# A change to a kernel

A Trainium2 kernel in raw Bass. Each change is traced through the code before it is run; then its result is given, and at the end why.

## The inputs

From the reference program:

~~~python
kernel_name = 'mk_recurrent_d1_jaxref_r8_1667d9'
~~~

The reference program's inputs, by name, type and shape:

~~~text
L0_attn_hidden_states: float32 [2, 1024, 256]
L0_attn_in_proj_w: float32 [1344, 256]
L0_attn_conv_w: float32 [768, 4]
L0_attn_conv_b: float32 [768]
L0_attn_dt_bias: float32 [64]
L0_attn_A_log: float32 [64]
L0_attn_D: float32 [64]
L0_attn_norm_w: float32 [512]
L0_attn_out_proj_w: float32 [256, 512]
L0_ffn_router_w: float32 [256, 8]
L0_ffn_gate_w: float32 [8, 256, 512]
L0_ffn_up_w: float32 [8, 256, 512]
L0_ffn_down_w: float32 [8, 512, 256]
~~~

## The kernel

This version passes the check below. Parts that the changes do not touch are left out, as marked.

~~~python
from contextlib import ExitStack
import concourse.bass as bass
import numpy as np
from concourse import mybir
FP32 = mybir.dt.float32
I32 = mybir.dt.int32
U32 = mybir.dt.uint32
ALU = mybir.AluOpType
ACT = mybir.ActivationFunctionType
AX = mybir.AxisListType
P = 128
BATCH, SEQ, DM = 2, 1024, 256
DIN, HEADS, HD, NST, KC = 512, 64, 8, 128, 4
EXPERTS, DFF = 8, 512
EPS = 1e-5
TOK = BATCH * SEQ
TILES = TOK // P
TB = SEQ // P
GT = 4
GROUPS = TILES // GT
GW = GT * P
QB = TB // GT
DK = DM // P
HB = DIN // P
XB = HB + 2
LEVELS = 7
SUF, NEXT = LEVELS - 1, LEVELS
SLOTS = NEXT + 1
XSLOTS = SUF + 1
KF = DFF // P
NT = TILES + EXPERTS - 1
WE = DK * DFF * 2 + KF * DM
RW = HEADS + EXPERTS
XW = DM + 2
OW = DM + 1
ZW = OW + DM
FXN = 4
RING_A, RING_D = 3, 5
C_ID, C_SUM, C_ONE, C_TRI, C_SHIFT = 0, 1, SLOTS + 1, SLOTS + 2, SLOTS + 3
C_MASK = C_SHIFT + 1
C_REACH = C_MASK + LEVELS - 1
N_CONST = C_REACH + 4
V_BIAS, V_ALOG, V_D = 0, HEADS, 2 * HEADS
LOG1P_DEGREE = 8
FACTORS = LOG1P_DEGREE // 2
# ... lines 46 to 59 left out
def log1p_factors():
    cheb = np.polynomial.chebyshev.Chebyshev.interpolate(
        lambda u: np.log1p(u) / u, LOG1P_DEGREE, domain=[0, 1])
    lead = cheb.convert(kind=np.polynomial.Polynomial, domain=[0, 1], window=[0, 1]).coef[-1]
    roots = [r for r in cheb.roots() if r.imag > 0]
    assert len(roots) == FACTORS and lead > 0
    return [(s ** 0.5, -s ** 0.5 * r.real, s * r.imag ** 2)
            for r, s in zip(roots, [lead] + [1.0] * (FACTORS - 1))]
BLOCKS = HB + XB
CUT = [0, 2, 5, 8]
CHUNKS = {"rank": (1, 0), "conv": (0, 1), "flush": (0, 0), "pair": (3, 0), "head": (1, 1), "norm": (0, 0),
          "mid": (0, 5), "turn": (2, 0), "tail": (1, 0)}
ORDER = [*range(HB, BLOCKS), *range(HB)]
# ... lines 73 to 91 left out
def schedule():
    first = [("conv", 0, i) for i in ORDER]
    steps = first[:3] + [("rank", 0, 0)] + first[3:] + [("flush", 0, ORDER[-1]), ("pair", 0, 0), ("head", 0, 0),
                                                        ("turn", 0, 0)]
    for b in range(BATCH):
        steps += steps_of(b * TB, b == BATCH - 1)
    out, place, a, d = [], {}, 3 * GROUPS, 0
    for kind, t, i in steps:
        place[kind, t, i] = (a, d)
        out.append((kind, t, i, a, d))
        a, d = a + CHUNKS[kind][0], d + CHUNKS[kind][1]
    return out, place, a, d
def mixer_moe_kernel(nc, x_in, w_main, w_dr, conv_c, head_v, norm_c, w_out, w_gate, w_up, w_down,
                     consts, out):
    STEPS, AT, A_END, D_END = schedule()
    FIRST = STEPS.index(("pair", 0, 0, *AT["pair", 0, 0]))
    A_P1 = 3 * GROUPS
    FACTOR = [tuple(float(v) for v in f) for f in log1p_factors()]
    x_dram = x_in.rearrange("(t p) d -> p t d", p=P)
    xs_dram = nc.dram_tensor("x_by_expert", [NT * P, XW], FP32).ap()
    z_dram = nc.dram_tensor("final_rows", [TOK + 2, DM], FP32).ap()
    o_dram = nc.dram_tensor("mixer_rows", [TOK + 2, ZW], FP32).ap()
    xs_tiles = xs_dram.rearrange("(t p) d -> p t d", p=P)
    o_tiles = o_dram[0:TOK, :].rearrange("(t p) d -> p t d", p=P)
    with ExitStack() as ctx:
        def sb(name, cols, dt=FP32):
            return ctx.enter_context(nc.sbuf_tensor(name, [P, cols], dt))
        def sem(name):
            return ctx.enter_context(nc.semaphore(name))
        CONST = sb("CONST", N_CONST * P)[:, :].rearrange("p (m t) -> p m t", m=N_CONST)
        W_MAIN = sb("W_MAIN", DK * 2 * (DIN + P))[:, :].rearrange("p (k n) -> p k n", k=DK)
        W_DR = sb("W_DR", DK * RW)[:, :].rearrange("p (k n) -> p k n", k=DK)
        CONVC = sb("CONVC", XB * 5)[:, :].rearrange("p (b j) -> p b j", j=5)
        HEADV = sb("HEADV", 3 * HEADS)
        DPART = sb("DPART", 1)
        NORMC = sb("NORMC", HB)
        W_OUT = sb("W_OUT", HB * DM)[:, :].rearrange("p (b n) -> p b n", b=HB)
        DT = sb("DT", TILES * HEADS)
        DA = sb("DA", TILES * HEADS)
        PROB = sb("PROB", TILES)
        POS = sb("POS", TILES, U32)
        EXPERT_OF = sb("EXPERT_OF", NT + 1, I32)
        MHALF = sb("MHALF", TILES)
        EA = sb("EA", HEADS)
        ZERO = sb("ZERO", XW)[:, :]
        ARENA_COLS = 41740
        ARENA = sb("ARENA", ARENA_COLS)
        EARLY = 4
        WEXP_FLAT = ARENA[:, FXN * XW:FXN * XW + EXPERTS * WE]
        WEXP = WEXP_FLAT.rearrange("p (e c) -> p e c", e=EXPERTS)
        place = [0]
        def part(cols):
            at = place[0]
            place[0] += cols
            assert place[0] <= ARENA_COLS, place[0]
            return ARENA[:, at:at + cols]
        XNT = part(DK * TOK).rearrange("p (k t) -> p k t", k=DK)
        HIST = part(XB * (KC - 1)).rearrange("p (b j) -> p b j", b=XB)
        CARRY = part(XB * (KC - 1)).rearrange("p (b j) -> p b j", b=XB)
        CTERM = part(XB * (KC - 1)).rearrange("p (b j) -> p b j", b=XB)
        XBC, GATE = [], []
        for _ in range(2):
# ... lines 154 to 158 left out
        XS = [part(XSLOTS * DIN).rearrange("p (l c) -> p l c", l=XSLOTS) for _ in range(2)]
        E = part(SLOTS * P).rearrange("p (l c h) -> p l c h", l=SLOTS, c=2)
        ETOT = [part(P).rearrange("p (c h) -> p c h", c=2) for _ in range(2)]
        E2 = [part(XSLOTS * HEADS).rearrange("p (l h) -> p l h", l=XSLOTS) for _ in range(2)]
        GM = [part((LEVELS - 1) * P).rearrange("p (l t) -> p l t", l=LEVELS - 1) for _ in range(2)]
        GD = [part(2) for _ in range(2)]
        GJUNK = part(2 * P)
        W0 = [part(P) for _ in range(2)]
        W1 = [part(P) for _ in range(2)]
        ET = [part(DIN) for _ in range(2)]
        ETN = [part(P) for _ in range(2)]
        ETS = [part(P) for _ in range(2)]
        DAR = [part(4 * HEADS).rearrange("p (c r h) -> p c r h", c=2, r=2) for _ in range(2)]
        Y = [part(DIN).rearrange("p (b t) -> p b t", b=HB) for _ in range(2)]
        PR = part(DIN // 2)
        HG = [part(DIN).rearrange("p (b t) -> p b t", b=HB) for _ in range(2)]
        SQ = [part(DIN).rearrange("p (b t) -> p b t", b=HB) for _ in range(2)]
        S = part(DIN)
        S1 = part(DIN)
        BT = [part(P) for _ in range(2)]
        XT = [part(DIN) for _ in range(2)]
        O = [part(OW) for _ in range(2)]
        ZERO1 = part(XW)
        SPP = part(GT * HEADS)
        SPQ = part(FACTORS * GT * HEADS).rearrange("p (f c) -> p f c", f=FACTORS)
        SPB = part(FACTORS)
        place[0] = conv_end
        X = part(TILES * XW).rearrange("p (t d) -> p t d", d=XW)
        XN = X
        XNS = [part(GT * DM).rearrange("p (c d) -> p c d", c=GT) for _ in range(2)]
        XTS = [part(GT * DM).rearrange("p (c k t) -> p c k t", c=GT, k=DK) for _ in range(2)]
        STATS = part(TILES * 6).rearrange("p (t s) -> p t s", t=TILES)
        MV = part(TILES * 2).rearrange("p (t s) -> p t s", t=TILES)
        VE = part(TILES)
        RS = part(TILES)
        DTR = part(TILES * RW)
        TE = TILES * EXPERTS
        SIG, R1, R2, HOT, RANK, TOTS = (part(TE) for _ in range(6))
        CUM = [part(TE), part(TE)]
        IOTA, IOTAF = part(EXPERTS), part(EXPERTS)
        IOTAT, IOTATF = part(NT * EXPERTS), part(NT * EXPERTS)
        FIRST_OF = part(TILES)
        CNTI, CNTS = part(EXPERTS).bitcast(I32), part(EXPERTS).bitcast(I32)
        CNTF, BASE128 = part(EXPERTS), part(EXPERTS)
        ENDS = [part(EXPERTS), part(EXPERTS)]
        LE = part(NT * EXPERTS)
        EXF = part(NT)
        POSF = part(TILES)
        IOTAK = part(TILES)
        place[0] = 0
        FX = [part(XW) for _ in range(FXN)]
        place[0] = FXN * XW + EXPERTS * WE
        FXT = [part(DM).rearrange("p (k t) -> p k t", k=DK) for _ in range(2)]
        FT = [part(DFF) for _ in range(2)]
        FG = [part(DFF) for _ in range(2)]
        FH = [part(DFF) for _ in range(2)]
        FHT = [part(DFF).rearrange("p (k t) -> p k t", k=KF) for _ in range(2)]
        TZ = [part(DM) for _ in range(2)]
        FY = [part(DM) for _ in range(2)]
        TOKENS = part(NT).bitcast(U32)
        ZG = [part(ZW) for _ in range(FXN)]
        RV = [part(1) for _ in range(FXN)]
        RN = [part(1) for _ in range(FXN)]
        GATED = [part(DM) for _ in range(2)]
        PROD = [part(DM) for _ in range(2)]
        BANKS = [ctx.enter_context(nc.psum_tensor(f"BANK{i}", [P, 512], FP32)) for i in range(RING_A + RING_D)]
        BA, BD = BANKS[:RING_A], BANKS[RING_A:]
        def sems(names):
            return [sem(n) for n in names.split()]
        a_written, a_moved, d_written, d_moved = sems("a_written a_moved d_written d_moved")
# ... lines 229 to 240 left out
        gd_ready, w0_ready, w1_ready, hg_ready, sq_made, p_chain, y_chain = sems(
            "gd_ready w0_ready w1_ready hg_ready sq_made p_chain y_chain")
        o_stored = sems("o_stored0 o_stored1")
        expert_loaded = [sem(f"expert_loaded{e}") for e in range(EXPERTS)]
        experts_in = sem("experts_in")
        fx_loaded = [sem(f"fx_loaded{i}") for i in range(FXN)]
        fxt_full, fxt_ready, fg_full, fu_full, ft_ready, fa_ready, fh_ready, fht_full, fht_ready, fy_full = sems(
            "fxt_full fxt_ready fg_full fu_full ft_ready fa_ready fh_ready fht_full fht_ready fy_full")
        tz_ready, fy_ready, token_kept, prod_made, z_made = sems("tz_ready fy_ready token_kept prod_made z_made")
        rows_made, rn_var, rn_ready, z_stored = sems("rows_made rn_var rn_ready z_stored")
        zg_loaded = [sem(f"zg_loaded{i}") for i in range(FXN)]
        z_scattered = sems("z_scattered0 z_scattered1")
        block = ctx.enter_context(nc.Block())
        SP_OPS = FACTORS + 1
        def ident():
            return CONST[:, C_ID, :]
        def odd(ap, lev):
            m = 1 << lev
            if len(ap.shape) == 2:
                return ap.rearrange("p (q o m) -> p q o m", o=2, m=m)[:, :, 1, :]
            return ap.rearrange("p b (q o m) -> p b q o m", o=2, m=m)[:, :, :, 1, :]
        BX, BG, BU, BH = ([BANKS[i], BANKS[4 + i]] for i in range(4))
        Z_CHUNKS = (LEVELS - 1) // 2
        OFF, NEW = Z_CHUNKS, Z_CHUNKS + 1
        def bank_of_a(n):
            return BA[n % RING_A]
        def bank_of_d(n):
            return BD[n % RING_D]
        def a_of(kind, t, j=0):
            return AT[kind, t, 0][0] + j + 1
        def d_of(kind, t, j=0):
            return AT[kind, t, 0][1] + j + 1
        def conv_of(q, i):
            return AT["conv", q, i][1] + 1
        def before(q, i):
            n = ORDER.index(i)
            return None if n == 0 or (q > 0 and n in CUT) else ORDER[n - 1]
        def nth_acc(q, i):
            return q * XB + i - HB + 1
        def nth_tanh(q, i):
            return q * BLOCKS + ORDER.index(i) + 1
        def cols_of(t):
            return slice((t % GT) * P, (t % GT + 1) * P)
        def heads_of(ap, t, n=1):
            return ap[:, t * HEADS:(t + n) * HEADS]
        def load_expert(e):
            signal = expert_loaded[e]
            nc.sync.dma_start(WEXP[:, e, 0:DK * DFF].rearrange("p (k n) -> p k n", k=DK),
                            w_gate[e].rearrange("(k p) n -> p k n", p=P)).then_inc(signal, 16)
            nc.sync.dma_start(WEXP[:, e, DK * DFF:2 * DK * DFF].rearrange("p (k n) -> p k n", k=DK),
                            w_up[e].rearrange("(k p) n -> p k n", p=P)).then_inc(signal, 16)
            nc.sync.dma_start(WEXP[:, e, 2 * DK * DFF:].rearrange("p (k n) -> p k n", k=KF),
                            w_down[e].rearrange("(k p) n -> p k n", p=P)).then_inc(signal, 16)
        @block.sync
        def _(sp):
            consts_dram = consts.rearrange("p (m t) -> p m t", m=N_CONST)
            for g in range(GROUPS):
                if g == 1:
                    sp.dma_start(CONST[:, 0:C_SUM, :], consts_dram[:, 0:C_SUM, :]).then_inc(ident_in, 16)
                    sp.dma_start(W_DR, w_dr.rearrange("(k p) n -> p k n", p=P)).then_inc(ident_in, 16)
                sp.dma_start(X[:, g * GT:(g + 1) * GT, 0:DM],
                             x_dram[:, g * GT:(g + 1) * GT, :]).then_inc(x_loaded[g], 16)
            sp.dma_start(CONST[:, C_SUM:, :], consts_dram[:, C_SUM:, :]).then_inc(consts_in, 16)
            sp.dma_start(HEADV[:, :], head_v[0:1, :].to_broadcast([P, 3 * HEADS])).then_inc(consts_in, 16)
            for r in range(2):
                sp.dma_start(DPART[r * HEADS:(r + 1) * HEADS, :],
                             head_v[:, V_D:V_D + HEADS].rearrange("o h -> h o")).then_inc(consts_in, 16)
            sp.dma_start(CONVC, conv_c.rearrange("p (b j) -> p b j", j=KC + 1)).then_inc(consts_in, 16)
            sp.dma_start(NORMC[:, :], norm_c).then_inc(consts_in, 16)
            sp.dma_start(W_OUT, w_out.rearrange("(b p) n -> p b n", p=P)).then_inc(consts_in, 16)
            sp.dma_start(W_MAIN, w_main.rearrange("(k p) n -> p k n", p=P)).then_inc(w_loaded, 16)
            sp.wait_ge(zero_made, 1)
            for par, unused in enumerate((ZERO, ZERO1)):
                n = (NT + 1 - par) // 2
                sp.dma_start(xs_tiles[:, par::2, :], unused.unsqueeze(1).to_broadcast([P, n, XW])).then_inc(slots_zeroed, 16)
            sp.dma_start(o_dram[0:TOK, OW:ZW], x_in).then_inc(rows_made, 16)
            sp.dma_start(o_dram[TOK:TOK + 2, 0:OW], ZERO[0:2, 0:OW]).then_inc(rows_made, 16)
            sp.dma_start(o_dram[TOK:TOK + 2, OW:ZW], ZERO[0:2, 0:DM]).then_inc(rows_made, 16)
            for t in range(TILES):
                sp.wait_ge(a_moved, a_of("tail", t))
                sp.dma_start(o_tiles[:, t:t + 1, 0:OW], O[t % 2].unsqueeze(1)).then_inc(o_stored[t % 2], 16)
                if t == TB + GT:
                    sp.wait_ge(hg_ready, TB + GT)
                    sp.wait_ge(scattered, 16 * TILES)
                    for k in range(FXN):
                        sp.dma_start(FX[k].unsqueeze(1), xs_tiles[:, k:k + 1, :]).then_inc(fx_loaded[k], 16)
                    for e in range(EARLY):
                        load_expert(e)
            def count_expert(e):
                sp.wait_ge(expert_loaded[e], 3 * 16)
                sp.sem_inc(experts_in, 1)
            for e in range(EARLY):
                count_expert(e)
            for par in range(2):
                sp.wait_ge(o_stored[par], 16 * (TILES // 2))
            for e in range(EARLY, EXPERTS):
                load_expert(e)
            for e in range(EARLY, EXPERTS):
                count_expert(e)
            def load_x(k, slot):
                sp.wait_ge(fh_ready, k - (FXN - 1))
                sp.dma_start(FX[slot].unsqueeze(1), xs_tiles[:, bass.ds(k, 1), :]).then_inc(fx_loaded[slot], 16)
            with sp.Fori(1, NT // FXN) as i:
                for slot in range(FXN):
                    load_x(i * FXN + slot, slot)
            for k in range(NT // FXN * FXN, NT):
                load_x(k, k % FXN)
            for par in range(2):
                sp.wait_ge(z_scattered[par], 16 * ((NT + 1 - par) // 2))
            rows = TOK // GROUPS
            for g in range(GROUPS):
                sp.dma_start(out[g * rows:(g + 1) * rows, :], z_dram[g * rows:(g + 1) * rows, :]).then_inc(z_stored, 16)
            sp.wait_ge(z_stored, 16 * GROUPS)
        @block.gpsimd
        def _(pool):
# ... lines 356 to 359 left out
            nc.gpsimd.memset(ZERO1[:, DM:DM + 1], float(TOK + 1))
            nc.gpsimd.memset(ZERO1[:, DM + 1:XW], 0.0).then_inc(zero_made, 1)
            nc.gpsimd.memset(MHALF[:, :], -0.5)
            for f in range(FACTORS):
# ... lines 364 to 378 left out
            for t in range(TILES):
                pool.indirect_dma_start(
                    out=xs_dram, out_offset=bass.IndirectOffsetOnAxis(ap=POS[:, t:t + 1], axis=0),
                    in_=XN[:, t, :], in_offset=None).then_inc(scattered, 16)
            pool.wait_ge(scattered, 16 * TILES)
            pool.wait_ge(da_ready, 1)
            def sources(t):
# ... lines 386 to 389 left out
                nc.gpsimd.tensor_tensor(
                    out=E2[par], in0=E[:, 0:XSLOTS, par, :],
                    in1=heads_of(DT, t).unsqueeze(1).to_broadcast([P, XSLOTS, HEADS]), op=ALU.mult).then_inc(e2_ready, 1)
                pool.wait_ge(e2_ready, t + 1)
                pool.wait_ge(a_moved, a_of("head", t))
                for slot in range(XSLOTS):
# ... lines 396 to 398 left out
                    nc.gpsimd.tensor_tensor(
                        out=XS[par][:, slot, :].rearrange("p (a h) -> p a h", a=HD),
                        in0=E2[par][:, slot, :].unsqueeze(1).to_broadcast([P, HD, HEADS]),
                        in1=XT[par].rearrange("p (a h) -> p a h", a=HD), op=ALU.mult).then_inc(x_scaled, 1)
            def pool_step(kind, t, i, a, d):
                par = t % 2
                if kind == "head" and t == 0:
                    sources(0)
                if kind == "mid":
                    q, u = t // GT, t % TB
                    pool.wait_ge(a_moved, a_of("turn", t, 1))
                    if t > 1:
                        pool.wait_ge(hg_ready, t - 1)
                    nc.gpsimd.tensor_tensor(
                        out=Y[par], in0=XBC[q % 2][:, 0:HB, cols_of(t)],
                        in1=ETS[par].unsqueeze(1).to_broadcast([P, HB, P]), op=ALU.mult).then_inc(y0_ready, 1)
                    if t > 0:
                        pool.wait_ge(d_moved, d_of("mid", t - 1, NEW))
# ... lines 417 to 432 left out
            def gather_rows(k):
                pool.wait_ge(token_kept, k + 1)
                if k >= FXN:
                    pool.wait_ge(z_made, k - FXN + 1)
                pool.indirect_dma_start(
                    out=ZG[k % FXN], out_offset=None, in_=o_dram,
                    in_offset=bass.IndirectOffsetOnAxis(ap=TOKENS[:, k:k + 1], axis=0)).then_inc(zg_loaded[k % FXN], 16)
            def inverse_norm(k):
                pool.wait_ge(rn_var, k + 1)
                nc.gpsimd.tensor_tensor(out=RN[k % FXN], in0=RV[k % FXN], in1=MHALF[:, 0:1],
                                        op=ALU.pow).then_inc(rn_ready, 1)
            def scatter_z(k):
                pool.wait_ge(z_made, k + 1)
                pool.indirect_dma_start(
                    out=z_dram, out_offset=bass.IndirectOffsetOnAxis(ap=TOKENS[:, k:k + 1], axis=0),
                    in_=FY[k % 2], in_offset=None).then_inc(z_scattered[k % 2], 16)
# ... lines 449 to 456 left out
        def _(act):
# ... lines 458 to 481 left out
            def conv_tanh(q, i):
                blk, bank = i - HB, bank_of_d(AT["conv", q, i][1])
                act.wait_ge(taps_done, nth_acc(q, i))
                nc.scalar.activation(bank[:, :], XBC[q % 2][:, blk, :], ACT.Tanh).then_inc(tanh_done, 1)
            def softplus_squares(g):
                if g > 0:
                    act.wait_ge(sp_chain, (g - 1) * SP_OPS + FACTORS)
                for f in range(FACTORS):
                    ins = nc.scalar.activation(SPQ[:, f, :], heads_of(DA, g * GT, GT), ACT.Square,
                                               scale=FACTOR[f][0], bias=SPB[:, f:f + 1])
                ins.then_inc(spq_made, 1)
            def act_step(kind, t, i, a, d):
# ... lines 494 to 528 left out
                if kind == "head":
                    if t > 1:
                        act.wait_ge(x_scaled, (t - 1) * XSLOTS)
                    act.wait_ge(a_written, a + 1)
                    nc.scalar.activation(XT[par], bank_of_a(a)[:, :], ACT.Copy).then_inc(a_moved, 1)
                    act.wait_ge(gd_ready, 2 * t + 2)
                    if t > 1:
                        act.wait_ge(a_moved, a_of("turn", t - 2, 1))
                    nc.scalar.activation(W0[par].rearrange("p (r h) -> p r h", r=2),
                                         heads_of(DT, t).unsqueeze(1).to_broadcast([P, 2, HEADS]), ACT.Copy,
                                         scale=GD[par][:, 0:1]).then_inc(w0_ready, 1)
                if kind == "turn":
                    if t > 1:
# ... lines 542 to 557 left out
                if kind == "tail":
                    act.wait_ge(a_written, a + 1)
                    if t > 1:
                        act.wait_ge(o_stored[par], 16 * (t // 2))
                    nc.scalar.activation(O[par], bank_of_a(a)[:, 0:OW], ACT.Copy).then_inc(a_moved, 1)
            act.wait_ge(taps_halved, 1)
            for s in STEPS[:3]:
# ... lines 565 to 567 left out
            act.wait_ge(abs_ready, 1)
            nc.scalar.activation(DA[:, :], DA[:, :], ACT.Exp, scale=-1.0).then_inc(u_ready, 1)
            act.wait_ge(u_ready, 1)
            act.wait_ge(spb_made, 1)
# ... lines 572 to 575 left out
            for s in STEPS[3:]:
                act_step(*s)
            def gate(k, par):
                act.wait_ge(fg_full, k + 1)
                nc.scalar.activation(FT[par], BG[par][:, :], ACT.Tanh, scale=0.5)
                nc.scalar.activation(FG[par], BG[par][:, :], ACT.Copy).then_inc(ft_ready, 1)
            def turned(k, par):
                act.wait_ge(fxt_full, k + 1)
                nc.scalar.activation(FXT[par], BX[par][:, 0:DM].rearrange("p (k t) -> p k t", k=DK),
                                     ACT.Copy).then_inc(fxt_ready, 1)
            def hidden(k, par):
                act.wait_ge(fht_full, k + 1)
                nc.scalar.activation(FHT[par], BH[par][:, :].rearrange("p (k t) -> p k t", k=KF),
                                     ACT.Copy).then_inc(fht_ready, 1)
            def output(k, par):
                act.wait_ge(fy_full, k + 1)
                nc.scalar.activation(TZ[par], BX[par][:, DM:2 * DM], ACT.Tanh, scale=0.5).then_inc(tz_ready, 1)
            turned(0, 0)
            gate(0, 0)
            turned(1, 1)
            gate(1, 1)
            turned(2, 0)
            hidden(0, 0)
            with act.Fori(0, (NT - 3) // 2) as i:
                for par in range(2):
                    k = i * 2 + (2 + par)
                    gate(k, par)
                    turned(k + 1, 1 - par)
                    hidden(k - 1, 1 - par)
                    output(k - 2, par)
            gate(NT - 1, 0)
            hidden(NT - 2, 1)
            output(NT - 3, 0)
            hidden(NT - 1, 0)
            output(NT - 2, 1)
            output(NT - 1, 0)
        @block.tensor
        def _(pe):
            pe.wait_ge(ident_in, 16 * 2)
# ... lines 615 to 631 left out
            def bank_a(n):
                pe.wait_ge(a_moved, n - RING_A + 1)
                return bank_of_a(n)
            def bank_d(n):
                if n >= RING_D:
                    pe.wait_ge(d_moved, n - RING_D + 1)
                return bank_of_d(n)
            def pe_step(kind, t, i, a, d):
# ... lines 640 to 673 left out
                if kind == "turn":
# ... lines 675 to 682 left out
                    pe.wait_ge(w0_ready, t + 1)
                    nc.tensor.transpose(bank[:, 2 * P:3 * P], W0[par], ident()).then_inc(a_written, 1)
                if kind == "mid":
                    for lev in range(1, LEVELS):
# ... lines 687 to 706 left out
                    pe.wait_ge(x_scaled, (t + 1) * XSLOTS)
                    pe.wait_ge(a_moved, a_of("turn", t, 1))
                    nc.tensor.matmul(bank[:, :], lhsT=BT[par], rhs=XS[par][:, SUF, :], start=True,
                                     stop=True).then_inc(d_written, 1)
# ... lines 711 to 728 left out
                pe_step(*s)
            pe.wait_ge(a_moved, A_END)
            pe.wait_ge(d_moved, D_END)
            def turn(k, par, slot, loads):
                pe.wait_ge(fx_loaded[slot], loads)
                pe.wait_ge(fy_ready, k + 1)
                for j in range(DK):
                    ins = nc.tensor.transpose(BX[par][:, j * P:(j + 1) * P], FX[slot][:, j * P:(j + 1) * P], ident())
                ins.then_inc(fxt_full, 1)
            def gate_up(k, par):
                e = pe.value_load(EXPERT_OF[0:1, bass.ds(k, 1)], min_val=0, max_val=EXPERTS - 1)
                pe.wait_ge(experts_in, e + 1)
                pe.wait_ge(fxt_ready, k + 1)
                for at, bank, full in ((0, BG[par], fg_full), (DK * DFF, BU[par], fu_full)):
                    for j in range(DK):
                        ins = nc.tensor.matmul(bank[:, :], lhsT=FXT[par][:, j, :],
                                               rhs=WEXP_FLAT[:, bass.ds(e * WE + (at + j * DFF), DFF)],
                                               start=(j == 0), stop=(j == DK - 1))
                    ins.then_inc(full, 1)
            def hidden(k, par):
                pe.wait_ge(fh_ready, k + 1)
                for j in range(KF):
                    ins = nc.tensor.transpose(BH[par][:, j * P:(j + 1) * P], FH[par][:, j * P:(j + 1) * P], ident())
                ins.then_inc(fht_full, 1)
            def down(k, par):
                e = pe.value_load(EXPERT_OF[0:1, bass.ds(k, 1)], min_val=0, max_val=EXPERTS - 1)
                pe.wait_ge(fht_ready, k + 1)
                for j in range(KF):
                    ins = nc.tensor.matmul(BX[par][:, DM:2 * DM], lhsT=FHT[par][:, j, :],
                                           rhs=WEXP_FLAT[:, bass.ds(e * WE + (2 * DK * DFF + j * DM), DM)],
                                           start=(j == 0), stop=(j == KF - 1))
                ins.then_inc(fy_full, 1)
            turn(0, 0, 0, 16)
            gate_up(0, 0)
            turn(1, 1, 1, 16)
            gate_up(1, 1)
            turn(2, 0, 2, 16)
            hidden(0, 0)
            with pe.Fori(0, (NT - 3) // FXN) as i:
                for j in range(FXN):
                    k, par, slot = i * FXN + (2 + j), j % 2, (3 + j) % FXN
                    gate_up(k, par)
                    turn(k + 1, 1 - par, slot, i * 16 + (16 if slot == 3 else 32))
                    hidden(k - 1, 1 - par)
                    down(k - 2, par)
            gate_up(NT - 1, 0)
            hidden(NT - 2, 1)
            down(NT - 3, 0)
            hidden(NT - 1, 0)
            pe.wait_ge(fy_ready, NT - 3 + 5)
            down(NT - 2, 1)
            down(NT - 1, 0)
        @block.vector
        def _(dve):
            chain = [0]
            def link(ins):
                chain[0] += 1
                ins.then_inc(dve_chain, 1)
                dve.wait_ge(dve_chain, chain[0])
            def tt(out, a, b, op):
                return nc.vector.tensor_tensor(out=out, in0=a, in1=b, op=op)
            def variances(g):
# ... lines 791 to 800 left out
                nc.vector.tensor_scalar_add(VE[:, g * GT:(g + 1) * GT].unsqueeze(2), MV[:, g * GT:(g + 1) * GT, 1:2],
                                            EPS).then_inc(var_ready, 1)
            variances(0)
            for g in range(GROUPS):
# ... lines 805 to 814 left out
            def by_expert(ap):
                return ap.rearrange("p (t e) -> p t e", e=EXPERTS)
            def over_tiles(ap):
                return ap.unsqueeze(1).to_broadcast([P, TILES, EXPERTS])
            def over_experts(ap):
                return ap.unsqueeze(2).to_broadcast([P, TILES, EXPERTS])
            dve.wait_ge(consts_in, 16 * 7)
            nc.vector.tensor_scalar(CONVC, CONVC, 0.5, None, ALU.mult).then_inc(taps_halved, 1)
            dve.wait_ge(iota_made, 1)
            nc.vector.tensor_copy(XN[:, :, DM:DM + 1], IOTAK.bitcast(I32).unsqueeze(2))
# ... lines 825 to 827 left out
            link(nc.vector.tensor_scalar_add(SIG, SIG, 1.0))
            link(nc.vector.reciprocal(SIG, SIG))
            link(nc.vector.reduce_max(PROB[:, :], by_expert(SIG), AX.X))
            nc.vector.tensor_scalar(XN[:, :, DM + 1:XW], PROB[:, :].unsqueeze(2), 0.5, None, ALU.mult)
            link(tt(by_expert(R1), by_expert(SIG), over_experts(PROB[:, :]), ALU.is_equal))
            link(tt(by_expert(R2), by_expert(R1), over_tiles(IOTAF), ALU.mult))
            link(nc.vector.tensor_reduce(FIRST_OF, by_expert(R2), AX.X, ALU.min))
            tt(by_expert(HOT), over_tiles(IOTAF), over_experts(FIRST_OF), ALU.is_equal).then_inc(hot_ready, 1)
            dve.wait_ge(a_moved, A_P1)
            by_head = DTR.rearrange("p (t c) -> p t c", c=RW)[:, :, 0:HEADS]
            tt(DT[:, :].rearrange("p (t h) -> p t h", h=HEADS), by_head,
               HEADV[:, V_BIAS:V_BIAS + HEADS].unsqueeze(1).to_broadcast([P, TILES, HEADS]), ALU.add).then_inc(v_ready, 1)
            rank = AT["rank", 0, 0][0]
            dve.wait_ge(a_written, rank + 1)
# ... lines 842 to 874 left out
            def softplus(g, k):
                dt, u = heads_of(DT, g * GT, GT), heads_of(DA, g * GT, GT)
                if k == 0:
                    dve.wait_ge(spq_made, g + 1)
                else:
                    dve.wait_ge(sp_chain, g * SP_OPS + k)
                if k < FACTORS:
                    ins = nc.vector.scalar_tensor_tensor(out=SPP, in0=SPQ[:, k, :], scalar=FACTOR[k][2],
                                                         in1=u if k == 0 else SPP, op0=ALU.add, op1=ALU.mult)
                else:
                    ins = nc.vector.scalar_tensor_tensor(out=dt, in0=dt, scalar=0.0, in1=SPP, op0=ALU.max, op1=ALU.add)
                ins.then_inc(sp_chain, 1)
            def rates(n):
                twice = [P, 2, 2, HEADS]
                dve.wait_ge(sp_chain, (n // 2 + 1) * SP_OPS)
                tt(DAR[n % 2], heads_of(DT, 2 * n, 2).rearrange("p (c h) -> p c h", c=2).unsqueeze(2).to_broadcast(twice),
                   EA[:, :].unsqueeze(1).unsqueeze(1).to_broadcast(twice), ALU.mult).then_inc(da_ready, 1)
            def first_softplus(n):
                if n == 0:
                    dve.wait_ge(ea_ready, 2)
                if n < SP_OPS:
                    softplus(0, n)
                elif n < SP_OPS + 2:
                    rates(n - SP_OPS)
            def carry(q):
                for j in range(KC - 1):
                    n = KC - 1 - j
                    w = CONVC[:, :, j:j + 1].to_broadcast([P, XB, n])
                    to = CARRY if j == 0 else CTERM[:, :, 0:n]
                    if j > 1:
                        dve.wait_ge(carry_chain, q // QB * 5 + 2 * j - 1)
                    tt(to, HIST[:, :, j:], w, ALU.mult).then_inc(carry_chain, 1)
                    if j > 0:
                        dve.wait_ge(carry_chain, q // QB * 5 + 2 * j)
                        tt(CARRY[:, :, 0:n], CARRY[:, :, 0:n], to, ALU.add).then_inc(carry_chain, 1)
# ... lines 910 to 927 left out
            def conv_silu(q, i):
                bank = bank_of_d(AT["conv", q, i][1])
                dve.wait_ge(tanh_done, nth_tanh(q, i))
                if i < HB:
                    half, other, to = GATE[q % 2][:, i, :], bank[:, :], GATE[q % 2][:, i, :]
                else:
                    half, other, to = bank[:, :], XBC[q % 2][:, i - HB, :], XBC[q % 2][:, i - HB, :]
                nc.vector.scalar_tensor_tensor(out=to, in0=half, scalar=1.0, in1=other,
                                               op0=ALU.add, op1=ALU.mult).then_inc(d_moved, 1)
            def dve_step(kind, t, i, a, d):
# ... lines 938 to 949 left out
                if kind == "head":
# ... lines 951 to 962 left out
                    nc.vector.scalar_tensor_tensor(
                        out=W1[par].rearrange("p (r h) -> p r h", r=2),
                        in0=E[:, NEXT, par, :].unsqueeze(1).to_broadcast([P, 2, HEADS]), scalar=GD[par][:, 1:2],
                        in1=heads_of(DT, t).unsqueeze(1).to_broadcast([P, 2, HEADS]),
                        op0=ALU.mult, op1=ALU.mult).then_inc(w1_ready, 1)
                if kind == "mid":
                    dve.wait_ge(a_moved, a_of("turn", t, 1))
                    def z_of(lev):
                        at = ((lev - 1) % 2) * HB * 64
                        return bank_of_d(d + (lev - 1) // 2)[:, at:at + HB * 64].rearrange("p (b n) -> p b n", b=HB)
                    def scale(lev):
                        if lev == 0:
                            pairs = XBC[q % 2][:, 0:HB, cols_of(t)].rearrange("p b (q o) -> p b q o", o=2)[:, :, :, 0]
                            decay = ETN[par].rearrange("p (q o) -> p q o", o=2)[:, :, 0]
                            tt(PR.rearrange("p (b q) -> p b q", b=HB), pairs,
                               decay.unsqueeze(1).to_broadcast([P, HB, 64]), ALU.mult).then_inc(p_chain, 1)
                            return
                        if lev % 2 == 1:
                            dve.wait_ge(d_written, d + lev // 2 + 1)
                        z = z_of(lev)
                        tt(z, z, ET[par][:, (lev - 1) * 64:lev * 64].unsqueeze(1).to_broadcast([P, HB, 64]),
                           ALU.mult).then_inc(p_chain, 1)
                    def add(lev):
                        dve.wait_ge(p_chain, t * P_TILE + lev + 1)
                        if lev == 0:
# ... lines 988 to 1002 left out
                    P_TILE, Y_TILE = LEVELS + 1, (LEVELS + 1) // 2
# ... lines 1004 to 1015 left out
                    tt(z, z, ET[par][:, (LEVELS - 1) * 64:].unsqueeze(1).to_broadcast([P, HB, P]),
                       ALU.mult).then_inc(p_chain, 1)
                    add(LEVELS - 1)
                    dve.wait_ge(p_chain, (t + 1) * P_TILE)
                    tt(Y[par], Y[par], z, ALU.add).then_inc(d_moved, 1)
                    dve.wait_ge(d_written, d + NEW + 1)
                    dve.wait_ge(s1_ready, t + 1)
                    tt(S, bank_of_d(d + NEW)[:, :], S1, ALU.add).then_inc(d_moved, 1)
                    dve.wait_ge(d_moved, d + NEW)
                    dve.wait_ge(d_moved, conv_of(q, HB - 1))
                    if t > 1:
                        dve.wait_ge(a_moved, a_of("tail", t - 2))
                        dve.wait_ge(sq_made, t - 1)
                    tt(HG[par], Y[par], GATE[q % 2][:, :, cols_of(t)], ALU.mult).then_inc(hg_ready, 1)
            for n, s in enumerate(STEPS):
                dve_step(*s)
# ... lines 1032 to 1034 left out
            def expert_half(k, par, slot):
                dve.wait_ge(ft_ready, k + 1)
                nc.vector.scalar_tensor_tensor(out=FG[par], in0=FT[par], scalar=1.0, in1=FG[par],
                                               op0=ALU.add, op1=ALU.mult).then_inc(fa_ready, 1)
                nc.vector.tensor_copy(TOKENS[:, k:k + 1], FX[slot][:, DM:DM + 1]).then_inc(token_kept, 1)
                dve.wait_ge(fu_full, k + 1)
                dve.wait_ge(fa_ready, k + 1)
                nc.vector.scalar_tensor_tensor(out=FH[par], in0=BU[par][:, :], scalar=FX[slot][:, DM + 1:XW], in1=FG[par],
                                               op0=ALU.mult, op1=ALU.mult).then_inc(fh_ready, 1)
            def row_variance(k):
                dve.wait_ge(zg_loaded[k % FXN], 16 * (k // FXN + 1))
                nc.vector.tensor_scalar(RV[k % FXN], ZG[k % FXN][:, DM:OW], 16 * 0.25 / DIN, 16 * EPS,
                                        ALU.mult, ALU.add).then_inc(rn_var, 1)
            def expert_output(k, par):
                slot = k % FXN
                dve.wait_ge(tz_ready, k + 1)
                nc.vector.scalar_tensor_tensor(out=GATED[par], in0=TZ[par], scalar=1.0, in1=BX[par][:, DM:2 * DM],
                                               op0=ALU.add, op1=ALU.mult).then_inc(fy_ready, 1)
                dve.wait_ge(rn_ready, k + 1)
                dve.wait_ge(fy_ready, k + 5)
                nc.vector.scalar_tensor_tensor(out=PROD[par], in0=ZG[slot][:, 0:DM], scalar=RN[slot], in1=GATED[par],
                                               op0=ALU.mult, op1=ALU.mult).then_inc(prod_made, 1)
                if k > 1:
                    dve.wait_ge(z_scattered[par], 16 * (k // 2))
                dve.wait_ge(prod_made, k + 1)
                tt(FY[par], PROD[par], ZG[slot][:, OW:ZW], ALU.add).then_inc(z_made, 1)
            for k in range(NT + 2):
                if k < NT:
                    expert_half(k, k % 2, k % FXN)
# ... lines 1064 to 1067 left out
def kernel(**inputs):
    import concourse.bacc as bacc
    from concourse.bass_utils import run_bass_kernel_spmd
    def get(name):
        return np.ascontiguousarray(inputs[name])
    def by_p(a):
        return a.reshape(HEADS, HD, *a.shape[1:]).swapaxes(0, 1).reshape(a.shape)
    w_in = get("L0_attn_in_proj_w")
    gate, x, bc, dt = w_in[:DIN], w_in[DIN:2 * DIN], w_in[2 * DIN:2 * DIN + 2 * NST], w_in[2 * DIN + 2 * NST:]
# ... lines 1077 to 1093 left out
    args = [nc.dram_tensor(f"in_{n}", a.shape, FP32, kind="ExternalInput").ap() for n, a in arrays.items()]
    out = nc.dram_tensor("out_0_dram", [TOK, DM], FP32, kind="ExternalOutput").ap()
# ... lines 1096 to 1099 left out
~~~

## The check

Each version is built for the chip and then run in the instruction-level simulator with its race detector on. The run must end, and the outputs must be finite and agree with the reference within bounds. A version can fail by a data race, a semaphore race, a deadlock, NaN or inf, wrong values, a read of memory that it has not written, or a refusal by the build. The simulator fills memory that was never written with NaN and refuses most reads of bytes that still belong to an earlier tile. The race detector takes semaphore waits and drains, with what follows from them, as order. Queue order serves between TensorE's matmuls and transposes, except in the row-tile case below; on another engine it does not order a compute instruction's write after an earlier compute instruction's read, whatever the distance. It also counts as data races, when nothing orders them, two engines on one PSUM bank and 32-partition quadrant, reads included; two matmuls from different row tiles of one tiling mode into one bank and quadrant; and two Pool instructions in which different Q7 cores both read or both write the same 16 partitions, the cores being counted from each operand's start partition. A wait on an engine's compute instruction covers its earlier compute instructions. Most reads of SBUF or PSUM bytes last written under another tensor's name are refused, padding included.

## Change 1, to the kernel above

~~~diff
--- before.py
+++ after.py
@@ -35,6 +35,7 @@
 OW = DM + 1
 ZW = OW + DM
 FXN = 4
+WSLOTS = 8
 RING_A, RING_D = 3, 5
 C_ID, C_SUM, C_ONE, C_TRI, C_SHIFT = 0, 1, SLOTS + 1, SLOTS + 2, SLOTS + 3
 C_MASK = C_SHIFT + 1
@@ -137,8 +138,7 @@
         ARENA_COLS = 41740
         ARENA = sb("ARENA", ARENA_COLS)
         EARLY = 4
-        WEXP_FLAT = ARENA[:, FXN * XW:FXN * XW + EXPERTS * WE]
-        WEXP = WEXP_FLAT.rearrange("p (e c) -> p e c", e=EXPERTS)
+        WEXP = ARENA[:, FXN * XW:FXN * XW + WSLOTS * WE].rearrange("p (e c) -> p e c", e=WSLOTS)
         place = [0]
         def part(cols):
             at = place[0]
@@ -207,18 +207,18 @@
         IOTAK = part(TILES)
         place[0] = 0
         FX = [part(XW) for _ in range(FXN)]
-        place[0] = FXN * XW + EXPERTS * WE
+        place[0] = FXN * XW + WSLOTS * WE
         FXT = [part(DM).rearrange("p (k t) -> p k t", k=DK) for _ in range(2)]
         FT = [part(DFF) for _ in range(2)]
         FG = [part(DFF) for _ in range(2)]
         FH = [part(DFF) for _ in range(2)]
-        FHT = [part(DFF).rearrange("p (k t) -> p k t", k=KF) for _ in range(2)]
         TZ = [part(DM) for _ in range(2)]
         FY = [part(DM) for _ in range(2)]
         TOKENS = part(NT).bitcast(U32)
         ZG = [part(ZW) for _ in range(FXN)]
         RV = [part(1) for _ in range(FXN)]
         RN = [part(1) for _ in range(FXN)]
+        PB = part(NT)
         GATED = [part(DM) for _ in range(2)]
         PROD = [part(DM) for _ in range(2)]
         BANKS = [ctx.enter_context(nc.psum_tensor(f"BANK{i}", [P, 512], FP32)) for i in range(RING_A + RING_D)]
@@ -241,11 +241,10 @@
         gd_ready, w0_ready, w1_ready, hg_ready, sq_made, p_chain, y_chain = sems(
             "gd_ready w0_ready w1_ready hg_ready sq_made p_chain y_chain")
         o_stored = sems("o_stored0 o_stored1")
-        expert_loaded = [sem(f"expert_loaded{e}") for e in range(EXPERTS)]
-        experts_in = sem("experts_in")
+        w_in = [sem(f"w_in{i}") for i in range(WSLOTS)]
         fx_loaded = [sem(f"fx_loaded{i}") for i in range(FXN)]
-        fxt_full, fxt_ready, fg_full, fu_full, ft_ready, fa_ready, fh_ready, fht_full, fht_ready, fy_full = sems(
-            "fxt_full fxt_ready fg_full fu_full ft_ready fa_ready fh_ready fht_full fht_ready fy_full")
+        fxt_full, fxt_ready, fg_full, fu_full, ft_ready, fa_ready, fh_ready, fy_full = sems(
+            "fxt_full fxt_ready fg_full fu_full ft_ready fa_ready fh_ready fy_full")
         tz_ready, fy_ready, token_kept, prod_made, z_made = sems("tz_ready fy_ready token_kept prod_made z_made")
         rows_made, rn_var, rn_ready, z_stored = sems("rows_made rn_var rn_ready z_stored")
         zg_loaded = [sem(f"zg_loaded{i}") for i in range(FXN)]
@@ -283,14 +282,14 @@
             return slice((t % GT) * P, (t % GT + 1) * P)
         def heads_of(ap, t, n=1):
             return ap[:, t * HEADS:(t + n) * HEADS]
-        def load_expert(e):
-            signal = expert_loaded[e]
-            nc.sync.dma_start(WEXP[:, e, 0:DK * DFF].rearrange("p (k n) -> p k n", k=DK),
-                            w_gate[e].rearrange("(k p) n -> p k n", p=P)).then_inc(signal, 16)
-            nc.sync.dma_start(WEXP[:, e, DK * DFF:2 * DK * DFF].rearrange("p (k n) -> p k n", k=DK),
-                            w_up[e].rearrange("(k p) n -> p k n", p=P)).then_inc(signal, 16)
-            nc.sync.dma_start(WEXP[:, e, 2 * DK * DFF:].rearrange("p (k n) -> p k n", k=KF),
-                            w_down[e].rearrange("(k p) n -> p k n", p=P)).then_inc(signal, 16)
+        def load_expert(k):
+            slot, signal = k % WSLOTS, w_in[k % WSLOTS]
+            e = nc.sync.value_load(EXPERT_OF[0:1, k:k + 1], min_val=0, max_val=EXPERTS - 1)
+            for at, w in ((0, w_gate), (DK * DFF, w_up)):
+                nc.sync.dma_start(WEXP[:, slot, at:at + DK * DFF].rearrange("p (k n) -> p k n", k=DK).unsqueeze(1),
+                                  w[bass.ds(e, 1)].rearrange("e (k p) n -> p e k n", p=P)).then_inc(signal, 16)
+            nc.sync.dma_start(WEXP[:, slot, 2 * DK * DFF:].rearrange("p (k n) -> p k n", k=KF).unsqueeze(1),
+                              w_down[bass.ds(e, 1)].rearrange("e (k p) n -> p e k n", p=P)).then_inc(signal, 16)
         @block.sync
         def _(sp):
             consts_dram = consts.rearrange("p (m t) -> p m t", m=N_CONST)
@@ -326,25 +325,17 @@
                         sp.dma_start(FX[k].unsqueeze(1), xs_tiles[:, k:k + 1, :]).then_inc(fx_loaded[k], 16)
                     for e in range(EARLY):
                         load_expert(e)
-            def count_expert(e):
-                sp.wait_ge(expert_loaded[e], 3 * 16)
-                sp.sem_inc(experts_in, 1)
-            for e in range(EARLY):
-                count_expert(e)
             for par in range(2):
                 sp.wait_ge(o_stored[par], 16 * (TILES // 2))
-            for e in range(EARLY, EXPERTS):
-                load_expert(e)
-            for e in range(EARLY, EXPERTS):
-                count_expert(e)
-            def load_x(k, slot):
+            for k in range(EARLY, WSLOTS):
+                load_expert(k)
+            for k in range(FXN, NT):
                 sp.wait_ge(fh_ready, k - (FXN - 1))
-                sp.dma_start(FX[slot].unsqueeze(1), xs_tiles[:, bass.ds(k, 1), :]).then_inc(fx_loaded[slot], 16)
-            with sp.Fori(1, NT // FXN) as i:
-                for slot in range(FXN):
-                    load_x(i * FXN + slot, slot)
-            for k in range(NT // FXN * FXN, NT):
-                load_x(k, k % FXN)
+                sp.dma_start(FX[k % FXN].unsqueeze(1), xs_tiles[:, k:k + 1, :]).then_inc(fx_loaded[k % FXN], 16)
+                later = k + WSLOTS - FXN
+                if later < NT:
+                    sp.wait_ge(fy_full, later - WSLOTS + 1)
+                    load_expert(later)
             for par in range(2):
                 sp.wait_ge(z_scattered[par], 16 * ((NT + 1 - par) // 2))
             rows = TOK // GROUPS
@@ -583,32 +574,17 @@
                 act.wait_ge(fxt_full, k + 1)
                 nc.scalar.activation(FXT[par], BX[par][:, 0:DM].rearrange("p (k t) -> p k t", k=DK),
                                      ACT.Copy).then_inc(fxt_ready, 1)
-            def hidden(k, par):
-                act.wait_ge(fht_full, k + 1)
-                nc.scalar.activation(FHT[par], BH[par][:, :].rearrange("p (k t) -> p k t", k=KF),
-                                     ACT.Copy).then_inc(fht_ready, 1)
             def output(k, par):
                 act.wait_ge(fy_full, k + 1)
-                nc.scalar.activation(TZ[par], BX[par][:, DM:2 * DM], ACT.Tanh, scale=0.5).then_inc(tz_ready, 1)
+                nc.scalar.activation(TZ[par], BX[par][:, DM:2 * DM], ACT.Tanh, scale=PB[:, k:k + 1]).then_inc(tz_ready, 1)
             turned(0, 0)
-            gate(0, 0)
-            turned(1, 1)
-            gate(1, 1)
-            turned(2, 0)
-            hidden(0, 0)
-            with act.Fori(0, (NT - 3) // 2) as i:
-                for par in range(2):
-                    k = i * 2 + (2 + par)
-                    gate(k, par)
-                    turned(k + 1, 1 - par)
-                    hidden(k - 1, 1 - par)
-                    output(k - 2, par)
-            gate(NT - 1, 0)
-            hidden(NT - 2, 1)
-            output(NT - 3, 0)
-            hidden(NT - 1, 0)
-            output(NT - 2, 1)
-            output(NT - 1, 0)
+            for k in range(NT + 2):
+                if k < NT:
+                    gate(k, k % 2)
+                if k + 1 < NT:
+                    turned(k + 1, (k + 1) % 2)
+                if k > 1:
+                    output(k - 2, k % 2)
         @block.tensor
         def _(pe):
             pe.wait_ge(ident_in, 16 * 2)
@@ -729,55 +705,38 @@
                 pe_step(*s)
             pe.wait_ge(a_moved, A_END)
             pe.wait_ge(d_moved, D_END)
-            def turn(k, par, slot, loads):
-                pe.wait_ge(fx_loaded[slot], loads)
+            def turn(k, par, slot):
+                pe.wait_ge(fx_loaded[slot], 16 * (k // FXN + 1))
                 pe.wait_ge(fy_ready, k + 1)
                 for j in range(DK):
                     ins = nc.tensor.transpose(BX[par][:, j * P:(j + 1) * P], FX[slot][:, j * P:(j + 1) * P], ident())
                 ins.then_inc(fxt_full, 1)
             def gate_up(k, par):
-                e = pe.value_load(EXPERT_OF[0:1, bass.ds(k, 1)], min_val=0, max_val=EXPERTS - 1)
-                pe.wait_ge(experts_in, e + 1)
+                pe.wait_ge(w_in[k % WSLOTS], 48 * (k // WSLOTS + 1))
                 pe.wait_ge(fxt_ready, k + 1)
                 for at, bank, full in ((0, BG[par], fg_full), (DK * DFF, BU[par], fu_full)):
-                    for j in range(DK):
-                        ins = nc.tensor.matmul(bank[:, :], lhsT=FXT[par][:, j, :],
-                                               rhs=WEXP_FLAT[:, bass.ds(e * WE + (at + j * DFF), DFF)],
-                                               start=(j == 0), stop=(j == DK - 1))
+                    for f in range(KF):
+                        for j in range(DK):
+                            ins = nc.tensor.matmul(bank[:, f * P:(f + 1) * P],
+                                                   lhsT=WEXP[:, k % WSLOTS, at + j * DFF + f * P:at + j * DFF + (f + 1) * P],
+                                                   rhs=FXT[par][:, j, :], start=(j == 0), stop=(j == DK - 1))
                     ins.then_inc(full, 1)
-            def hidden(k, par):
+            def down(k, par):
                 pe.wait_ge(fh_ready, k + 1)
                 for j in range(KF):
-                    ins = nc.tensor.transpose(BH[par][:, j * P:(j + 1) * P], FH[par][:, j * P:(j + 1) * P], ident())
-                ins.then_inc(fht_full, 1)
-            def down(k, par):
-                e = pe.value_load(EXPERT_OF[0:1, bass.ds(k, 1)], min_val=0, max_val=EXPERTS - 1)
-                pe.wait_ge(fht_ready, k + 1)
-                for j in range(KF):
-                    ins = nc.tensor.matmul(BX[par][:, DM:2 * DM], lhsT=FHT[par][:, j, :],
-                                           rhs=WEXP_FLAT[:, bass.ds(e * WE + (2 * DK * DFF + j * DM), DM)],
-                                           start=(j == 0), stop=(j == KF - 1))
+                    at = 2 * DK * DFF + j * DM
+                    ins = nc.tensor.matmul(BX[par][:, DM:2 * DM], lhsT=FH[par][:, j * P:(j + 1) * P],
+                                           rhs=WEXP[:, k % WSLOTS, at:at + DM], start=(j == 0), stop=(j == KF - 1))
                 ins.then_inc(fy_full, 1)
-            turn(0, 0, 0, 16)
-            gate_up(0, 0)
-            turn(1, 1, 1, 16)
-            gate_up(1, 1)
-            turn(2, 0, 2, 16)
-            hidden(0, 0)
-            with pe.Fori(0, (NT - 3) // FXN) as i:
-                for j in range(FXN):
-                    k, par, slot = i * FXN + (2 + j), j % 2, (3 + j) % FXN
-                    gate_up(k, par)
-                    turn(k + 1, 1 - par, slot, i * 16 + (16 if slot == 3 else 32))
-                    hidden(k - 1, 1 - par)
-                    down(k - 2, par)
-            gate_up(NT - 1, 0)
-            hidden(NT - 2, 1)
-            down(NT - 3, 0)
-            hidden(NT - 1, 0)
-            pe.wait_ge(fy_ready, NT - 3 + 5)
-            down(NT - 2, 1)
-            down(NT - 1, 0)
+            turn(0, 0, 0)
+            for k in range(NT + 2):
+                if k < NT:
+                    gate_up(k, k % 2)
+                if k + 1 < NT:
+                    turn(k + 1, (k + 1) % 2, (k + 1) % FXN)
+                if k > 1:
+                    pe.wait_ge(fy_ready, k + 1)
+                    down(k - 2, k % 2)
         @block.vector
         def _(dve):
             chain = [0]
@@ -828,7 +787,7 @@
             link(nc.vector.tensor_scalar_add(SIG, SIG, 1.0))
             link(nc.vector.reciprocal(SIG, SIG))
             link(nc.vector.reduce_max(PROB[:, :], by_expert(SIG), AX.X))
-            nc.vector.tensor_scalar(XN[:, :, DM + 1:XW], PROB[:, :].unsqueeze(2), 0.5, None, ALU.mult)
+            nc.vector.tensor_scalar(XN[:, :, DM + 1:XW], PROB[:, :].unsqueeze(2), 0.25, None, ALU.mult)
             link(tt(by_expert(R1), by_expert(SIG), over_experts(PROB[:, :]), ALU.is_equal))
             link(tt(by_expert(R2), by_expert(R1), over_tiles(IOTAF), ALU.mult))
             link(nc.vector.tensor_reduce(FIRST_OF, by_expert(R2), AX.X, ALU.min))
@@ -1036,14 +995,14 @@
                 dve.wait_ge(ft_ready, k + 1)
                 nc.vector.scalar_tensor_tensor(out=FG[par], in0=FT[par], scalar=1.0, in1=FG[par],
                                                op0=ALU.add, op1=ALU.mult).then_inc(fa_ready, 1)
+                nc.vector.tensor_copy(PB[:, k:k + 1], FX[slot][:, DM + 1:XW])
                 nc.vector.tensor_copy(TOKENS[:, k:k + 1], FX[slot][:, DM:DM + 1]).then_inc(token_kept, 1)
                 dve.wait_ge(fu_full, k + 1)
                 dve.wait_ge(fa_ready, k + 1)
-                nc.vector.scalar_tensor_tensor(out=FH[par], in0=BU[par][:, :], scalar=FX[slot][:, DM + 1:XW], in1=FG[par],
-                                               op0=ALU.mult, op1=ALU.mult).then_inc(fh_ready, 1)
+                tt(FH[par], BU[par][:, :], FG[par], ALU.mult).then_inc(fh_ready, 1)
             def row_variance(k):
                 dve.wait_ge(zg_loaded[k % FXN], 16 * (k // FXN + 1))
-                nc.vector.tensor_scalar(RV[k % FXN], ZG[k % FXN][:, DM:OW], 16 * 0.25 / DIN, 16 * EPS,
+                nc.vector.tensor_scalar(RV[k % FXN], ZG[k % FXN][:, DM:OW], 4 * 0.25 / DIN, 4 * EPS,
                                         ALU.mult, ALU.add).then_inc(rn_var, 1)
             def expert_output(k, par):
                 slot = k % FXN
@@ -1057,7 +1016,8 @@
                 if k > 1:
                     dve.wait_ge(z_scattered[par], 16 * (k // 2))
                 dve.wait_ge(prod_made, k + 1)
-                tt(FY[par], PROD[par], ZG[slot][:, OW:ZW], ALU.add).then_inc(z_made, 1)
+                nc.vector.scalar_tensor_tensor(out=FY[par], in0=PROD[par], scalar=PB[:, k:k + 1], in1=ZG[slot][:, OW:ZW],
+                                               op0=ALU.mult, op1=ALU.add).then_inc(z_made, 1)
             for k in range(NT + 2):
                 if k < NT:
                     expert_half(k, k % 2, k % FXN)
~~~

### Trace

1. The hunks in order.
   - `WSLOTS = 8`; WEXP becomes 8 weight slots, still `8 * WE`. FHT goes and `PB = part(NT)` comes.
   - Semaphores: `expert_loaded*`, `experts_in`, `fht_full` and `fht_ready` go; `w_in[0..7]` come.
   - `load_expert(k)` reads EXPERT_OF on the sync queue and loads tile k's weights into slot `k % 8`.
   - The SP tail is unrolled: FX loads plus weight loads for `later = k + 4`.
   - ACT: `hidden` is removed, the loop unrolled, `output` takes `scale=PB[:, k:k + 1]`.
   - PE: `gate_up` swaps operands, `hidden` (transposes FH into BH) is removed, `down` reads FH directly; new order gate_up(k), turn(k+1), down(k-2).
   - DVE: the probability column is 0.25, PB is copied, FH is an unscaled product, RV constants go from 16 to 4, FY multiplies by PB.

2. Space. FHT freed 2 × 512 columns and PB takes NT = 16 + 8 - 1 = 23. The expert layout's need shrinks, and the weight area is 8 × 3072 columns as before. This closes.

3. Weight slots. `w_in[slot]` gains 48 per load. gate_up(k) waits `48 * (k // WSLOTS + 1)`: k=0 waits 48, k=8 waits 96, k=22 (slot 6) waits 144. Could a later load fill the count early? Load 8 is issued at SP trip k=4, after `sp.wait_ge(fy_full, later - WSLOTS + 1)` = 1, hence after down(0), which follows gate_up(0) and its wait of 48 in PE order. Load 22 at trip 18 waits fy_full 15, which is down(14), the last reader of slot 6. Each wait is for the full total of the loads issued so far, so no partial DMA count can pass.

4. EXPERT_OF on the sync queue. The first read follows `sp.wait_ge(hg_ready, TB + GT)` and the scatter wait. Its writer is in left-out lines, so nothing can be decided beyond this: a DVE writer ahead of the steps would be covered by hg_ready.

5. Deadlock in SP. At trip k it waits fh_ready k-3 and fy_full k-3, so down(k-4) must finish. That is in PE iteration k-2, after turn(k-1), whose FX load is from SP trip k-1. Trip 4 needs down(0), in PE iteration 2, which needs only FX 0..3. No cycle is seen.

6. Operand layout of gate_up. lhsT is a 128-column weight slice and rhs is FXT, giving [hidden, token] in columns `f*P:(f+1)*P`. Each f starts again in one bank. `start` clears bits across the bank, but chunk f-1 has already finished its two matmuls and its data stays. down takes FH chunk j as lhsT with hidden on partitions, so the contraction is right.

7. Scaling. FG = 2·silu(g), so FH = 2h and down gives 2·hW. With PB = p/4, tanh's argument is 2·hW·p/4 = 0.5·p·hW, as before. GATED·PB = (1 + tanh)·p·hW/2, half of the old GATED. RV going from 16 to 4 doubles RN. These agree.

8. PB ordering. DVE copies PB before FH's `fh_ready`; down(k) waits fh_ready and ACT `output` waits fy_full, so the read is ordered. In expert_output the tz_ready wait carries the same chain. A [P,1] SBUF operand is legal as an activation scale and as a vector scalar.

9. BX banks. turn(k+1) waits fy_ready k+2. expert_output(k) waits `fy_ready, k + 5` just after its own increment, implying four earlier increments in unprinted lines, so k+2 means expert_output(k-3) is done, the last user of that parity. down(k-2) comes after gate_up(k)'s fxt_ready k+1, so turned(k)'s read of that bank is finished. This is ordered.

10. Waits removed with PE's `hidden`. The old order had hidden(k-2) at iteration k-1: `pe.wait_ge(fh_ready, k - 1)`, then all reads of FH[k%2], before gate_up(k). The new first wait on fh_ready for tile k-2 is in down(k-2), at iteration k after gate_up(k). FH, BU, FG and FT depend on this.

11. FH. Can expert_half(k) overwrite FH[k%2] before down(k-2) has read it? The writer is `tt(FH[par], BU[par][:, :], FG[par], ALU.mult)`, behind `ft_ready k+1`, `fu_full k+1` and `fa_ready k+1`. ft_ready comes from ACT gate(k), itself behind fg_full k+1. Both full signals come from gate_up(k).
    - k=2: PE issues gate_up(2), then turn(3), then waits fy_ready 3, then down(0) waits fh_ready 1 and reads FH[0]. DVE expert_half(2) needs only gate_up(2) and gate(2), then writes FH[0].
    - Earlier DVE waits: expert_output(0) waits tz_ready 1, which would cover down(0). The printed calls show expert_half(k) first in trip k. ACT also issues output(k-2) after gate(k), so ft_ready cannot imply it.
    - Could expert_output(k-2) precede expert_half(k) on DVE? For k=2 that would place it in trip 1. The loop runs to NT+2 = 25 trips with expert_half only while k < NT, matching outputs two trips later: tile 22's output in trip 24.
    - k=10: down(8) comes after gate_up(10) and turn(11); expert_half(10) writes FH[0] on gate_up(10). k=22: down(20) against expert_half(22), the same.
    No wait orders down's read before this write. FH has two buffers and three live tiles.

12. BU and FG at the first trips. gate_up(2) writes BU[0], which expert_half(0) reads. In the expert loop, PE's earlier waits are w_in, fx_loaded, fxt_ready 3 (ACT only) and turn(2)'s fy_ready 3. If the four prior increments all come before the expert loop, nothing orders this either; the same holds for ACT gate(2) overwriting FT[0] and FG[0]. From k=4, turn(k) waits for expert_output(k-4), which follows expert_half(k-2), so later trips close. The early trips rest partly on unprinted lines.

13. Weighing. Slots, banks BX, scaling and SP progress hold. Step 11 stands on printed lines and exists on every schedule: FH[k%2] is written by VectorE while TensorE's down(k-2) still has to read it, with only gate_up(k) between them. The detector should flag it as a data race. Wrong values could also follow, but the unordered pair comes first. The forecast is a data race on FH, with BU/FG possibly at k=2.

Verdict before the run: it fails with a data race (chance of passing: 4 in 100).

### Result

The version failed with a data race.

~~~text
PsumBankConflict: PSUM bank conflict (core 0): PE WRITE(BANK2) and the earlier DVE READ(BANK2) both use PSUM bank 2, partitions 0-31, and nothing orders them: the earlier instruction is DVE instruction #647 and engine PE is only synchronized with DVE instructions through #643.
Prior Instruction I-5481 : DVE TensorTensor wait:S[fa_ready]>=1 out=[dt.float32@ARENA_set+28168:[[41740, 128], [1, 512]]] in=[dt.float32@BANK2_set:[[512, 128], [1, 512]], dt.float32@ARENA_set+27144:[[41740, 128], [1, 512]]] op=AluOpType.mult  update:S[fh_ready]++1
Current Instruction I-3469 :  PE Matmult out=[dt.float32@BANK2_set:[[512, 128], [1, 128]]] in=[dt.float32@ARENA_set+25608:[[41740, 128], [1, 128]], dt.float32@ARENA_set+8200:[[41740, 128], [1, 128]]] start_tensor_calc=True stop_tensor_calc=False tile_size=(128, 128) tile_position=(0, 0) 
~~~

## Trying a fix

Step 12 found this fault. BANK2 is `BU[0]`: the read waiting `fa_ready` 1 is `expert_half(0)`, and the matmul reading weights at 8200 (1032 + 2 × 3072 + 1024) opens `gate_up(2)`'s up half. `gate_up` needs `fh_ready`; step 11's FH overwrite needs `fy_full`.

~~~diff
--- before.py
+++ after.py
@@ -713,4 +713,6 @@
                 ins.then_inc(fxt_full, 1)
             def gate_up(k, par):
+                if k > 1:
+                    pe.wait_ge(fh_ready, k - 1)
                 pe.wait_ge(w_in[k % WSLOTS], 48 * (k // WSLOTS + 1))
                 pe.wait_ge(fxt_ready, k + 1)
@@ -998,4 +1000,6 @@
                 nc.vector.tensor_copy(PB[:, k:k + 1], FX[slot][:, DM + 1:XW])
                 nc.vector.tensor_copy(TOKENS[:, k:k + 1], FX[slot][:, DM:DM + 1]).then_inc(token_kept, 1)
+                if k > 1:
+                    dve.wait_ge(fy_full, k - 1)
                 dve.wait_ge(fu_full, k + 1)
                 dve.wait_ge(fa_ready, k + 1)
~~~

`gate_up(k)` now follows `expert_half(k-2)`, freeing BU and, through `fg_full`, FT and FG. `expert_half(k)` follows `down(k-2)`, freeing FH. The new risk is a cycle: `down(k-2)` follows `turn(k+1)`, whose `fy_ready` k+2 likely needs `expert_output(k-3)`, in the earlier DVE trip k-1, and whose FX load needs `expert_half(k-3)`. No cycle appears. Left-out lines around EXPERT_OF and the first increments of `fy_ready` remain the main doubt. Chance of passing: 85 in 100.

The patched version passed the check.

The pass confirms the two waits together, with no deadlock; it does not show that either alone suffices, and no chip ran the patched version. The patch cures the fault: `gate_up(k)` gives up running ahead of `expert_half(k-2)`, and `expert_half(k)` waits for `down(k-2)`. A third FH buffer, for which the freed FHT columns leave room, could replace the second wait. The deadlock argument leaned on left-out lines about `fy_ready` and about the trip in which VectorE calls `expert_output`.

## Why change 1 failed

The rule is the checker's: two engines on one PSUM bank and quadrant need an order. Before the change, PE's `hidden(k-2)` waited for `fh_ready` and read FH ahead of `gate_up(k)`, so it guarded both BU and FH. On a chip BU could be overwritten before it is read, and the Trainium skill's PSUM page says that accesses by two engines to one bank and quadrant at the same time raise `PSUM_COLLISION`; whether the two meet in time was not run.

The trace in hindsight. The forecast of a data race was right. Steps 10 and 12 decide it: step 10 lists the lost `fh_ready` wait and names BU, and step 12 names the reported pair.

Step 13 is false in its order: "The forecast is a data race on FH, with BU/FG possibly at k=2". `gate_up(2)` precedes `down(0)` on PE, and the BU pair came first. If the four earlier `fy_ready` increments come before the expert loop, k=3 is open too, since turn(3) asks only `fy_ready` 4 and down(0) only `fh_ready` 1.

Step 12 left the BU pair open because of left-out lines; the message settled that PE was not ordered after the read. Step 11's FH race follows from the printed waits if `expert_output(k-2)` runs in trip k, which the loop's `NT + 2` trips suggest but left-out lines decide; no run reported it. The patched version closes it with the `fy_full` wait. Step 4's EXPERT_OF writer stays unprinted, though the passing run found no fault in those reads.

To carry over. When a stage is removed from a software pipeline, list each wait it held and which later writes, to PSUM banks and to buffers, that wait or the stage's own reads protected; here moving the `fh_ready` wait from before `gate_up(k)` to after it freed a PSUM bank too early.
